# A change to a kernel

A Trainium2 kernel in raw Bass. Each change is traced through the code before it is run; then its result is given, and at the end why.

## The inputs

From the reference program:

~~~python
kernel_name = 'mk_decoder_preln_d4_seqx_r8_e7a077'
~~~

The reference program's inputs, by name, type and shape:

~~~text
x: float32 [8, 256, 128]
ctx_1024: float32 [8, 256, 128]
mask_Bx1xSxS2_ff0: float32 [8, 1, 256, 256]
L0_attn_w_attn: float32 [384, 128]
L0_attn_b_attn: float32 [384]
L0_attn_la_attn: float32 [32, 128]
L0_attn_lb_attn: float32 [384, 32]
L0_attn_w_proj: float32 [128, 128]
L0_attn_b_proj: float32 [128]
L0_attn_la_proj: float32 [32, 128]
L0_attn_lb_proj: float32 [128, 32]
L0_xattn_Wq: float32 [128, 128]
L0_xattn_bq: float32 [128]
L0_xattn_Wk: float32 [128, 128]
L0_xattn_bk: float32 [128]
L0_xattn_Wv: float32 [128, 128]
L0_xattn_bv: float32 [128]
L0_xattn_Wo: float32 [128, 128]
L0_xattn_bo: float32 [128]
L0_ffn_w_gate: int32 [384, 128]
L0_ffn_w_up: int32 [384, 128]
L0_ffn_w_down: int32 [128, 384]
L1_attn_Wq: float32 [128, 128]
L1_attn_Wk: float32 [128, 128]
L1_attn_Wv: float32 [128, 128]
L1_attn_Wo: float32 [128, 128]
L1_xattn_Wgq: float32 [64, 128]
L1_xattn_bgq: float32 [64]
L1_xattn_Wgk: float32 [64, 128]
L1_xattn_bgk: float32 [64]
L1_xattn_w_gate: float32 []
L1_xattn_b_gate: float32 []
L1_xattn_Wh: float32 [128, 128]
L1_xattn_bh: float32 [128]
L1_ffn_gate_w: float32 [8, 128]
L1_ffn_w1: float32 [8, 128, 512]
L1_ffn_w2: float32 [8, 512, 128]
L2_attn_Wq: float32 [128, 128]
L2_attn_Wk: float32 [128, 128]
L2_attn_Wv: float32 [128, 128]
L2_attn_Wo: float32 [128, 128]
L2_xattn_Wq: float32 [128, 128]
L2_xattn_Wk: float32 [128, 128]
L2_xattn_Wv: float32 [128, 128]
L2_ffn_gate_w: float32 [16, 128]
L2_ffn_w1: float32 [16, 128, 256]
L2_ffn_w2: float32 [16, 256, 128]
L3_xattn_wo_w: float32 [128, 128]
L3_xattn_wo_b: float32 [128]
L3_ffn_router_w: float32 [8, 128]
L3_ffn_expert_gate: float32 [8, 128, 256]
L3_ffn_expert_up: float32 [8, 128, 256]
L3_ffn_expert_down: float32 [8, 256, 128]
L3_ffn_shared_gate: float32 [128, 256]
L3_ffn_shared_up: float32 [128, 256]
L3_ffn_shared_down: float32 [256, 128]
~~~

## The kernel

This version passes the check below. Parts that the changes do not touch are left out, as marked.

~~~python
from contextlib import ExitStack
from dataclasses import dataclass
import numpy as np
import concourse.bass as bass
from concourse import mybir
# ... lines 6 to 11 stand in the diff
P = 128
B, S, D = 8, 256, 128
TPB = S // P
NT = B * TPB
H, HD = 16, 8
# ... lines 17 to 22 stand in the diff
        self.sem, self.n = sem, n
    def credit(self, eng):
        eng.sem_inc(self.sem, self.n)
# ... lines 26 to 29 left out
class Chain:
    def __init__(self, eng, count):
        self.eng, self.count, self.k, self.b = eng, count, 0, 0
    def batch(self, b):
        self.b, self.k = b, 0
    def step(self, ins):
        ins.then_inc(self.count.sem, 1)
        self.k += 1
        self.eng.wait_ge(self.count.sem, self.count.now(self.b, self.k))
# ... lines 39 to 52 left out
class Mem:
    def __init__(self, nc, ctx):
        def sb(name, shape, dt=F32):
            return ctx.enter_context(nc.sbuf_tensor(name, shape, dt))
        self.x = sb("x_resid", [P, NT, D])
        self.ctx = sb("ctx_nat", [P, NT, D])
        self.ctxT = sb("ctx_T", [P, NT * P])
        self.stats = sb("bn_stats", [P, TPB, 6])
        self.agg = sb("bn_aggr", [P, TPB, 2])
        self.mv = sb("mean_var", [P, NT, 2])
# ... lines 63 to 65 left out
        self.ident = sb("ident", [P, P])
        self.identb = sb("identb", [P, P], BF16)
# ... lines 68 to 75 left out
        def _(act):
            act.preload_act_table_set("natural_log_exp_and_others")
            nc.scalar.activation(mem.lnv[:], mem.mv[:, :, 1], ACT.Ln, bias=mem.eps[:]).then_inc(sem, 1)
            act.wait_ge(sem, 1)
            nc.scalar.activation(mem.rstd[:], mem.lnv[:], ACT.Exp, scale=-0.5).then_inc(sem, 1)
# ... lines 81 to 108 left out
def load_and_turn(nc, mem, w, dram):
    with ExitStack() as ctx:
        sems = ctx.enter_context(Semaphores(nc))
        def sb(name, shape, dt=F32):
            return ctx.enter_context(nc.sbuf_tensor(name, shape, dt))
        def sem(name):
            return sems(name)
# ... lines 116 to 127 left out
        gates = {"L1_ffn_gate_w": 8, "L2_ffn_gate_w": 16, "L3_ffn_router_w": 8}
        gate_nat = {n: sb("nat_" + n, [e, P]) for n, e in gates.items()}
        rings = 6
        psum = [ctx.enter_context(nc.psum_tensor(f"turn{i}", [P, P], F32)) for i in range(rings)]
        lora = ctx.enter_context(nc.psum_tensor("lora", [P, 4 * P], F32))
# ... lines 133 to 139 stand in the diff
        turns += [(lb_attn[:, j, :], lbT_attn[:, j * P:(j + 1) * P]) for j in range(3)]
# ... lines 141 to 143 left out
        turns += [(gate_nat[n][:], w[n][:]) for n in gates]
        turns += [(mem.ctx[:, t, :], mem.ctxT[:, t * P:(t + 1) * P]) for t in range(NT)]
# ... lines 146 to 176 left out
        late = [
# ... lines 178 to 181 left out
        with nc.Block() as block:
            @block.sync
            def _(sp):
                for dst, src in firsts:
                    sp.dma_start(dst, src).then_inc(first, 16)
                for dst, src in loads:
# ... lines 188 to 193 stand in the diff
                nc.gpsimd.iota(lane[:], pattern=[[0, P]], base=0, channel_multiplier=1).then_inc(lanes, 1)
                for dst in (mem.ident, mem.identb):
                    steps.step(nc.gpsimd.memset(dst[:], 0.0))
                    steps.step(nc.gpsimd.affine_select(out=dst[:], in_=dst[:], compare_op=ALU.not_equal, fill=1.0,
                                                       base=0, pattern=[[-1, P]], channel_multiplier=1))
# ... lines 199 to 215 left out
                for dst in (w["sel"][:],):
                    steps.step(nc.gpsimd.memset(dst, 0.0))
                    for off in (0, 32):
                        steps.step(nc.gpsimd.affine_select(out=dst, in_=dst, compare_op=ALU.not_equal, fill=1.0,
                                                           base=-off, pattern=[[-1, H], [0, P]], channel_multiplier=1))
                steps.step(nc.gpsimd.memset(w["rows"][:], 1.0))
                steps.step(nc.gpsimd.affine_select(out=w["rows"][:], in_=w["rows"][:], compare_op=ALU.is_ge, fill=0.0, base=0,
                                                   pattern=[[-HD, H]], channel_multiplier=1))
                steps.step(nc.gpsimd.affine_select(out=w["rows"][:], in_=w["rows"][:], compare_op=ALU.is_ge, fill=0.0,
                                                   base=HD - 1, pattern=[[HD, H]], channel_multiplier=-1))
                steps.step(nc.gpsimd.memset(w["neg_ones"][:], -1.0))
                steps.step(nc.gpsimd.memset(w["neg_tri"][:], -1.0))
                steps.step(nc.gpsimd.affine_select(out=w["neg_tri"][:], in_=w["neg_tri"][:], compare_op=ALU.is_ge,
                                                   fill=0.0, base=0, pattern=[[-1, P]], channel_multiplier=1))
                steps.step(nc.gpsimd.memset(w["ones"][:], 1.0))
                steps.step(nc.gpsimd.memset(w["earlier"][:], 1.0))
                steps.step(nc.gpsimd.affine_select(out=w["earlier"][:], in_=w["earlier"][:], compare_op=ALU.is_gt,
                                                   fill=0.0, base=0, pattern=[[1, P]], channel_multiplier=-1))
                steps.step(nc.gpsimd.memset(mem.ones_row[:], 1.0))
# ... lines 235 to 240 stand in the diff
                    for r in range(2):
                        at = w["place"][:, a, :].rearrange("p (j r e) -> p j r e", j=4, r=2)[:, :, r, 0:HD]
                        steps.step(nc.gpsimd.affine_select(out=at, in_=at, compare_op=ALU.not_equal, fill=1.0, base=-64 * a - 32 * r,
                                                           pattern=[[-HD, 4], [-1, HD]], channel_multiplier=1))
                steps.step(nc.gpsimd.memset(w["spread"][:], 0.0))
                at = w["spread"][:].rearrange("p (i e) -> p i e", e=16)
                steps.step(nc.gpsimd.affine_select(out=at, in_=at, compare_op=ALU.not_equal, fill=1.0, base=-HD,
                                                   pattern=[[-16, 8], [0, 16]], channel_multiplier=1))
# ... lines 249 to 266 left out
            def _(act):
                for i, (src, dst) in enumerate(turns):
                    if i % 2 == 0:
                        act.wait_ge(turned, i + 1)
                        nc.scalar.copy(dst, psum[i % rings][0:src.shape[1], 0:src.shape[0]]).then_inc(moved_act, 1)
            @block.vector
            def _(dve):
# ... lines 274 to 293 left out
                for i, (src, dst) in enumerate(turns):
                    if i % 2 == 1:
                        dve.wait_ge(turned, i + 1)
                        nc.vector.tensor_copy(dst, psum[i % rings][0:src.shape[1], 0:src.shape[0]]).then_inc(moved_dve, 1)
# ... lines 298 to 305 left out
                    steps.step(nc.vector.tensor_scalar(r[:, :, 0:HD // 2], a[:, :, HD // 2:HD], -1.0, None, ALU.mult))
                    steps.step(nc.vector.tensor_copy(r[:, :, HD // 2:HD], a[:, :, 0:HD // 2]))
# ... lines 308 to 313 stand in the diff
                steps.step(nc.vector.tensor_scalar(w["b_gate"][:], w["b_gate"][:], 0.5, None, ALU.mult))
# ... lines 315 to 334 left out
def quad_heads(nc, mem, w, name, *, wq, wk, wv, wo, wq_rot=None, wk_rot=None, bq=None, bk=None, bv=None, bo=None,
               cross=False, mask, scale, loads=()):
    KINDS = ((0, 0), (1, 0), (1, 1))
    SLOTS, ITEMS, SLOT = 6, 12, 32
    RING = 3
    SCORE_AT = ((0, 0), (2, 0), (2, 1), (2, 2), (0, 1), (0, 2))
    rope = wq_rot is not None
    biased = bo is not None
    with ExitStack() as ctx:
        sems = ctx.enter_context(Semaphores(nc))
        def sb(n, shape, dt=F32):
            return ctx.enter_context(nc.sbuf_tensor(f"{name}_{n}", shape, dt))
        def ps(n):
            return ctx.enter_context(nc.psum_tensor(f"{name}_{n}", [P, 512], F32))
        def sem(n):
            return sems(f"{name}_{n}")
        h = sb("h", [P, TPB, D])
        hT = sb("hT", [P, 2, S])
# ... lines 353 to 358 left out
        probs = sb("probs", [P, 2, 2, 3, 512])
# ... lines 360 to 363 left out
        psL = [ps(f"psL{i}") for i in range(RING)]
# ... lines 365 to 377 left out
        s_yT, s_out, s_x = sem("yT_ready"), sem("out_done"), sem("x_done")
        s_rq, s_rk = sem("q_roped"), sem("k_roped")
        chain = sem("dve_chain")
# ... lines 381 to 384 left out
                def _(sp):
                    for dst, src in loads:
                        sp.dma_start(dst, src).then_inc(w["late"], 16)
# ... lines 388 to 424 left out
                def warm(n):
                    for _ in range(n):
                        nc.tensor.matmul(psL[2][:], mem.identb[:], mem.identb[:].unsqueeze(1).to_broadcast([P, 4, P]), start=True, stop=True)
# ... lines 428 to 434 left out
                def turn(b):
                    pe.wait_ge(s_h, b + 1)
                    if b >= 1:
                        pe.wait_ge(s_v, b)
                    for t in range(TPB):
                        last = nc.tensor.transpose(psM[:, t * P:(t + 1) * P], h[:, t, :], mem.ident[:])
                    last.then_inc(s_turn, 1)
# ... lines 442 to 831 left out
def masked_heads(nc, mem, w, name, *, wo, bo, dram_mask, probs_at):
# ... lines 833 to 835 left out
    with ExitStack() as ctx:
        sems = ctx.enter_context(Semaphores(nc))
        def sb(n, shape, dt=F32):
            return ctx.enter_context(nc.sbuf_tensor(f"{name}_{n}", shape, dt))
        def ps(n):
            return ctx.enter_context(nc.psum_tensor(f"{name}_{n}", [P, 512], F32))
        def sem(n):
            return sems(f"{name}_{n}")
# ... lines 844 to 846 left out
        mrow, rest = sb("mask_rows", [P, 2, TPB, S]), sb("mask_rest", [P, TPB, S])
# ... lines 848 to 851 left out
        probs = probs_at.rearrange("p (f a k n) -> p f a k n", f=2, a=2, k=4)
# ... lines 853 to 855 left out
        psL = [ps(f"psL{i}") for i in range(RING)]
# ... lines 857 to 869 left out
        s_yT, s_out, s_x = sem("yT_ready"), sem("out_done"), sem("x_done")
        chain = sem("dve_chain")
        with nc.Block() as block:
            @block.sync
            def _(sp):
                for b in range(B):
                    if b >= 2:
                        sp.wait_ge(s_red, ITEMS * (b - 1))
                        sp.wait_ge(s_split, b - 1)
                    sp.dma_start(mrow[:, b % 2, :, :], dram_mask[b, 0, :, :].rearrange("(t p) k -> p t k", p=P)).then_inc(s_mask[b % 2], 16)
            @block.gpsimd
            def _(pool):
# ... lines 882 to 928 left out
                for b in range(2, B):
                    keys(b)
                    queries(b)
                    split(b)
                    keep_v(b)
            @block.tensor
            def _(pe):
                def warm(n):
                    for _ in range(n):
                        nc.tensor.matmul(psL[2][:], mem.identb[:], mem.identb[:].unsqueeze(1).to_broadcast([P, 4, P]), start=True, stop=True)
                def out_rows():
                    nc.tensor.matmul(psN[:, 0:D], mem.ones_row[0:1, 0:P], mem.bias[0:1, bo, :], start=True, stop=True)
                    for a in range(2):
                        last = nc.tensor.matmul(psN[:, (a + 1) * P:(a + 2) * P], w["place"][:, a, :], wo, start=True, stop=True)
                    last.then_inc(s_rows, 1)
                def turn(b):
                    pe.wait_ge(s_h, b + 1)
                    if b >= 1:
                        pe.wait_ge(s_hT, b)
                    for t in range(TPB):
                        last = nc.tensor.transpose(psM[:, t * P:(t + 1) * P], h[:, t, :], mem.ident[:])
                    last.then_inc(s_turn, 1)
# ... lines 951 to 1011 left out
                def turn_max(b):
                    pe.wait_ge(s_mx, b + 1)
                    if b >= 2:
                        pe.wait_ge(s_x, b - 1)
# ... lines 1016 to 1020 left out
                def spread_sums(b):
                    pe.wait_ge(s_raw, b + 1)
                    pe.wait_ge(s_nm, min(b + 2, B))
                    if b >= 1:
                        pe.wait_ge(s_x, b)
                    nc.tensor.matmul(psN[:], w["spread"][:], raw[:], start=True, stop=True).then_inc(s_den, 1)
                def project(b):
                    pe.wait_ge(s_yT, b + 1)
                    for t in range(TPB):
                        for a in range(2):
                            last = nc.tensor.matmul(psN[:, t * P:(t + 1) * P], yT[:, a, t * P:(t + 1) * P], wo_rows[:, a, :],
                                                    start=a == 0, stop=a == 1)
                    last.then_inc(s_out, 1)
                out_rows()
                warm(20)
                for b in range(2):
                    turn(b)
                    warm(4)
                warm(12)
                for k in range(4):
                    first_scores(k)
                    warm(10)
                turn_max(0)
                for m in range(SLOTS, SLOTS + 2):
                    free_score_banks(m)
                    for a in range(2):
                        score(m, a)
                for b in range(B):
                    for n in range(SLOTS):
                        m = SLOTS * (b + 1) + n + 2
                        i = ITEMS * b + 2 * n
                        ahead = m < SLOTS * B
# ... lines 1053 to 1232 left out
        sems = ctx.enter_context(Semaphores(nc))
        def sb(n, shape, dt=F32):
            return ctx.enter_context(nc.sbuf_tensor(f"{name}_{n}", shape, dt))
        def ps(n):
            return ctx.enter_context(nc.psum_tensor(f"{name}_{n}", [P, 512], F32))
        def sem(n):
            return sems(f"{name}_{n}")
        h = sb("h", [P, TPB, D])
        hT = sb("hT", [P, 2, S])
# ... lines 1242 to 1245 left out
        probs = probs_at.rearrange("p (f a k n) -> p f a k n", f=2, a=2, k=3)
        raw, rest, yT = sb("raw", [P, 2, S]), sb("rest", [P, 2, S]), sb("yT", [P, 2, S])
        wo_rows, wv_nat, wv_rows = sb("wo_rows", [P, 2, P]), sb("wv_nat", [P, P]), sb("wv_rows", [P, 2, P])
        psL = [ps(f"psL{i}") for i in range(6)]
# ... lines 1250 to 1258 left out
        s_raw, s_den, s_rest, s_yT, s_out, s_x = (sem("raw_ready"), sem("sums_spread"), sem("rest_ready"), sem("yT_ready"),
                                                  sem("out_done"), sem("x_done"))
        chain = sem("dve_chain")
# ... lines 1262 to 1299 left out
                def warm(n):
                    for _ in range(n):
                        nc.tensor.matmul(psL[5][:], mem.identb[:], mem.identb[:].unsqueeze(1).to_broadcast([P, 4, P]), start=True, stop=True)
# ... lines 1303 to 1610 left out
        sems = ctx.enter_context(Semaphores(nc))
        def sb(n, shape, dt=F32):
            return ctx.enter_context(nc.sbuf_tensor(f"{name}_{n}", shape, dt))
        def ps(n):
            return ctx.enter_context(nc.psum_tensor(f"{name}_{n}", [P, 512], F32))
        def sem(n):
            return sems(f"{name}_{n}")
        h, hT = sb("h", [P, HB, TPB, D]), sb("hT", [P, TB, S])
# ... lines 1619 to 1623 left out
        mx, neg, total, rec = sb("mx", [P, 2, TPB]), sb("neg", [P, 2, TPB]), sb("total", [P, 2, TPB]), sb("rec", [P, 2, TPB])
# ... lines 1625 to 1629 left out
        s_mid, s_h, s_turn, s_hT = sem("centred"), sem("h_ready"), sem("h_turned"), sem("hT_ready")
# ... lines 1631 to 1635 left out
        s_y, s_yt, s_yT, s_out, s_x = sem("y_ready"), sem("y_turned"), sem("yT_ready"), sem("out_done"), sem("x_done")
        s_bn, s_bias, s_bias_kept, s_biased = sem("stats_chain"), sem("bias_spread"), sem("bias_kept"), sem("x_biased")
# ... lines 1638 to 1646 left out
                def _(pool):
                    pool.wait_ge(s_bias_kept, 1)
                    for b in range(B):
                        pool.wait_ge(s_h, b + 1)
                        at = mem.x[:, b * TPB:(b + 1) * TPB, :]
                        nc.gpsimd.tensor_tensor(at, at, out_bias[:].unsqueeze(1).to_broadcast([P, TPB, D]), ALU.add).then_inc(s_biased, 1)
            @block.tensor
            def _(pe):
                def turn(b):
                    pe.wait_ge(s_h, b + 1)
                    if b >= 1:
                        pe.wait_ge(s_hT, b)
                    for t in range(TPB):
                        last = nc.tensor.transpose(psT[:, t * P:(t + 1) * P], h[:, b % HB, t, :], mem.ident[:])
                    last.then_inc(s_turn, 1)
# ... lines 1662 to 1817 left out
                def keep_y(b):
                    act.wait_ge(s_yt, b + 1)
                    if b >= 2:
                        act.wait_ge(s_out, b - 1)
                    nc.scalar.copy(yT[:, b % 2, :], psV[:, S:2 * S]).then_inc(s_yT, 1)
# ... lines 1823 to 1942 left out
def normalize_and_turn(nc, mem, w, name, hT, h_all=None, router=None):
    with ExitStack() as ctx:
        sems = ctx.enter_context(Semaphores(nc))
        def sb(n, shape, dt=F32):
            return ctx.enter_context(nc.sbuf_tensor(f"{name}_{n}", shape, dt))
        def count(n, k=1):
# ... lines 1949 to 1953 left out
        s_h, s_turned, s_hT, s_all, s_routed, s_logits = (count(n) for n in (
            "h_ready", "h_turned", "hT_ready", "hT_kept", "routed", "logits_kept"))
        chain = count("norm_chain", 1 + (h_all is not None))
# ... lines 1957 to 2021 left out
        sems = ctx.enter_context(Semaphores(nc))
        def count(n, k=1):
# ... lines 2024 to 2026 left out
        s_hs, s_turned, s_kept = count("scaled"), count("scaled_turned"), count("scaled_kept")
        with nc.Block() as block:
            @block.vector
            def _(dve):
                s_hs.credit(dve)
                with dve.Fori(0, B) as b:
                    dve.wait_ge(s_turned.sem, s_turned.before(b, 1))
                    nc.vector.tensor_tensor(hs[:], tile2(h_all, b), score[:, bass.ds(b * TPB, TPB)].unsqueeze(2).to_broadcast([P, TPB, D]),
                                            ALU.mult).then_inc(s_hs.sem, 1)
# ... lines 2036 to 2046 left out
            def _(act):
                s_kept.credit(act)
                with act.Fori(0, B) as b:
                    act.wait_ge(s_turned.sem, s_turned.now(b, 1))
                    mem.settle(act)
                    nc.scalar.copy(hsT[:, bass.ds(b * S, S)], psT[:, 0:S]).then_inc(s_kept.sem, 1)
def experts(nc, mem, w, name, members, func, gates=None, stats=True):
# ... lines 2054 to 2060 left out
        sems = ctx.enter_context(Semaphores(nc))
        def sb(n, shape, dt=F32):
            return ctx.enter_context(nc.sbuf_tensor(f"{name}_{n}", shape, dt))
        def ps(n):
            return [ctx.enter_context(nc.psum_tensor(f"{name}_{n}{i}", [P, 512], F32)) for i in range(2)]
        def count(n, k=1):
            return Count(sems(f"{name}_{n}"), k)
        hid = sb("hidden", [P, 2, chunks, S])
        act_out = sb("activated", [P, 2, 2, S]) if glu else None
        psG, psU, psY = ps("psG"), ps("psU") if glu else None, ps("psY")
        n_gates = gates.shape[2] if gates is not None else 1
        gate = sb("gate", [P, TPB, n_gates]) if gates is not None else None
        s_up, s_act, s_hid, s_down, s_add = (count("up_done", U), count("act_done", U), count("hidden_ready", U), count("down_done", J),
                                             count("added", J))
        if not glu:
            s_hid = s_act
        chain = count("dve_chain", 5 * stats + (gates is not None))
# ... lines 2078 to 2162 left out
def turn_and_route(nc, mem, w, name, gate, n, logits, hT=None, h_all=None):
    CHUNK = 4
    CHUNKS = NT // CHUNK
    with ExitStack() as ctx:
        sems = ctx.enter_context(Semaphores(nc))
        def sb(name_, shape, dt=F32):
            return ctx.enter_context(nc.sbuf_tensor(f"{name}_{name_}", shape, dt))
        def ps(name_):
            return ctx.enter_context(nc.psum_tensor(f"{name}_{name_}", [P, 512], F32))
        def sem(name_):
            return sems(f"{name}_{name_}")
# ... lines 2174 to 2176 left out
            hT = sb("hT", [P, NT * P])
        psT, psR = [ps(f"psT{i}") for i in range(CHUNKS)], ps("psR")
        s_rstd, s_mean, s_h, s_turned, s_hT, s_routed, s_logits = (sem(x) for x in (
            "scales", "centred", "h_ready", "h_turned", "hT_ready", "routed", "logits_kept"))
# ... lines 2181 to 2205 left out
                def turn(c):
                    pe.wait_ge(s_h, c + 1)
                    for t in range(CHUNK):
                        last = nc.tensor.transpose(psT[c][:, t * P:(t + 1) * P], h_all[:, c * CHUNK + t, :], mem.ident[:])
                    last.then_inc(s_turned, 1)
# ... lines 2211 to 2220 left out
        sems = ctx.enter_context(Semaphores(nc))
        def sb(n, shape, dt=F32):
            return ctx.enter_context(nc.sbuf_tensor(f"{name}_{n}", shape, dt))
        def sem(n):
            return sems(f"{name}_{n}")
        R = B * E
        mx, total = sb("mx", [P, NT, 1]), sb("total", [P, NT, 1])
        ex, ready = sb("exp", [P, NT, E]), sb("probs", [P, TPB, B, E])
        rows, left = sb("rows", [R, S]), [sb(f"left{i}", [R, S]) for i in range(2)]
# ... lines 2230 to 2233 left out
        chain, e_done, turned, back_turned = sem("chain"), sem("exp_done"), sem("rows_turned"), sem("marks_turned")
# ... lines 2235 to 2263 left out
            def _(act):
                act.wait_ge(chain, 2)
                nc.scalar.activation(ex[:], ex[:], ACT.Exp).then_inc(e_done, 1)
# ... lines 2267 to 2283 left out
def chosen_experts(nc, mem, w, name, h_all, place, place_rows, gate_rows, w1, w2, spread_at, E, keep):
    CHUNKS, PAIRS = w1.shape[2] // P, B // 2
    R = B * E
    with ExitStack() as ctx:
        sems = ctx.enter_context(Semaphores(nc))
        def sb(n, shape, dt=F32):
            return ctx.enter_context(nc.sbuf_tensor(f"{name}_{n}", shape, dt))
        def ps(n):
            return ctx.enter_context(nc.psum_tensor(f"{name}_{n}", [P, 512], F32))
        def sem(n):
            return sems(f"{name}_{n}")
        pick = sb("pick", [P, 2, TPB, E, keep])
        inner = sb("inner", [P, E, B * keep])
        hid, wide = sb("hidden", [P, 2, CHUNKS, B * keep]), sb("gates_wide", [P, 2, S])
        put = spread_at.rearrange("p (c e q) -> p c e q", c=PAIRS, e=E)
        psU, psY, psB, psX = ([ps(f"{n}{i}") for i in range(2)] for n in ("psU", "psY", "psB", "psX"))
        s_pick, s_in, s_inner = sem("picked"), sem("gathered"), sem("inner_ready")
        s_up, s_hid, s_down, s_y = sem("up_done"), sem("hidden_ready"), sem("down_done"), sem("y_ready")
        s_wide, s_gate, s_put, s_out, s_x, s_bn = sem("widened"), sem("gates_wide"), sem("put_ready"), sem("out_done"), sem("x_done"), sem("stats_done")
        with nc.Block() as block:
# ... lines 2304 to 2310 left out
                        last = nc.vector.tensor_tensor(pick[:, b % 2, t, :, :], at, w["count"][:].unsqueeze(1).to_broadcast([P, E, keep]),
                                                       ALU.is_equal)
# ... lines 2313 to 2318 left out
                def add(b):
                    dve.wait_ge(s_out, b + 1)
                    xb = mem.x[:, b * TPB:(b + 1) * TPB, :]
                    nc.vector.tensor_tensor(xb, xb, psX[b % 2][:, 0:S].rearrange("p (t d) -> p t d", t=TPB), ALU.add).then_inc(s_x, 1)
# ... lines 2323 to 2362 left out
                def up(e, c):
                    u = e * CHUNKS + c
                    if u >= 2:
                        pe.wait_ge(s_hid, u - 1)
                    nc.tensor.matmul(psU[u % 2][:], w1[:, e, c * P:(c + 1) * P], inner[:, e, :], start=True, stop=True).then_inc(s_up, 1)
# ... lines 2368 to 2403 left out
            def _(act):
                act.preload_act_table(ACT.Gelu)
                def keep_y(e):
                    act.wait_ge(s_down, e + 1)
                    nc.scalar.copy(inner[:, e, :], psY[e % 2][:]).then_inc(s_y, 1)
                def keep_gates(i):
# ... lines 2410 to 2412 left out
                    nc.scalar.copy(wide[:, i % 2, :], psB[i % 2][:, S:2 * S]).then_inc(s_gate, 1)
                for b in range(B):
                    act.wait_ge(s_in, b + 1)
                    nc.scalar.copy(inner[:, :, b * keep:(b + 1) * keep], psX[b % 2][:].rearrange("p (e k) -> p e k", e=E)).then_inc(s_inner, 1)
                for e in range(E):
                    for c in range(CHUNKS):
                        u = e * CHUNKS + c
                        act.wait_ge(s_up, u + 1)
                        if e >= 2:
                            act.wait_ge(s_down, e - 1)
                        nc.scalar.activation(hid[:, e % 2, c, :], psU[u % 2][:], ACT.Gelu).then_inc(s_hid, 1)
# ... lines 2424 to 2427 left out
def first_best(nc, steps, w, probs, best, equal, key, onehot, n):
    wide = [P, NT, n]
    steps.step(nc.vector.tensor_reduce(best, probs, AX.X, ALU.max))
    steps.step(nc.vector.tensor_tensor(equal, probs, best.to_broadcast(wide), ALU.is_equal))
    desc = w["desc"][:, 0:n].unsqueeze(1).to_broadcast(wide)
# ... lines 2433 to 2439 stand in the diff
            return ctx.enter_context(nc.sbuf_tensor(f"{name}_{n}", shape, dt))
        def sem(n):
            return sems(f"{name}_{n}")
# ... lines 2443 to 2460 stand in the diff
            def _(dve):
                steps = Chain(dve, Count(chain, 0))
# ... lines 2463 to 2486 stand in the diff
        def sb(n, shape, dt=F32):
            return ctx.enter_context(nc.sbuf_tensor(f"{name}_{n}", shape, dt))
        def sem(n):
            return sems(f"{name}_{n}")
        top, key, equal = sb("top", [P, NT, 1]), sb("key", [P, NT, 1]), sb("equal", [P, NT, E])
        chain, e_done = sem("chain"), sem("exp_done")
        with nc.Block() as block:
            @block.vector
            def _(dve):
                steps = Chain(dve, Count(chain, 0))
                first_best(nc, steps, w, logits[:], top[:], equal[:], key[:], gates[:], E)
                dve.wait_ge(e_done, 1)
                steps.step(nc.vector.tensor_scalar(score[:], score[:], 1.0, None, ALU.add))
                steps.step(nc.vector.reciprocal(score[:], score[:]))
            @block.scalar
            def _(act):
                act.wait_ge(chain, 1)
                nc.scalar.activation(score[:], top[:, :, 0], ACT.Exp, scale=-1.0).then_inc(e_done, 1)
def decoder(nc, dram, out):
    with ExitStack() as ctx:
        def sb(name, shape, dt=F32):
            return ctx.enter_context(nc.sbuf_tensor(name, shape, dt))
        mem = Mem(nc, ctx)
# ... lines 2510 to 2531 left out
        w["rows"] = sb("head_rows", [P, H])
# ... lines 2533 to 2535 left out
        w["neg_tri"], w["neg_ones"], w["ones"], w["earlier"] = (sb(n, [P, P]) for n in ("neg_tri", "neg_ones", "ones", "earlier"))
# ... lines 2537 to 2542 stand in the diff
        causal = Hidden(at, None, at, (at, None, at))
        trinity = Hidden(tb[:, 0, 0:P], tb[:, 1, 0:P], tb[:, 1, P:S], (tb[:, 0, 0:P], tb[:, 1, 0:P], tb[:, 1, P:S]))
        qk = float(HD) ** -0.5
# ... lines 2546 to 2550 left out
        with nc.sbuf_tensor("hT0", [P, NT * P], F32) as hT:
# ... lines 2552 to 2557 left out
        with nc.sbuf_tensor("h1", [P, NT, D], F32) as h_all, nc.sbuf_tensor("logits1", [P, NT, 8], F32) as logits, \
                nc.sbuf_tensor("place1", [P, TPB, B * 8], F32) as place, nc.sbuf_tensor("place_rows1", [B * 8, S], BF16) as place_rows, \
                nc.sbuf_tensor("gate_rows1", [B * 8, S], F32) as gate_rows:
            turn_and_route(nc, mem, w, "L1n", w["L1_ffn_gate_w"][:], 8, logits, h_all=h_all)
            choose_by_expert(nc, mem, w, "L1r", logits, place, place_rows, gate_rows, 8, keep)
            chosen_experts(nc, mem, w, "L1f", h_all, place, place_rows, gate_rows, w["L1_ffn_w1"], w["L1_ffn_w2"],
                           w["scores"][:, 0:(B // 2) * 8 * S], 8, keep)
# ... lines 2565 to 2576 stand in the diff
                nc.sbuf_tensor("h3", [P, NT, D], F32) as h_all, nc.sbuf_tensor("logits3", [P, NT, 8], F32) as logits, \
                nc.sbuf_tensor("gates3", [P, NT, 8], F32) as gates, nc.sbuf_tensor("score3", [P, NT], F32) as score:
            turn_and_route(nc, mem, w, "L3n", w["L3_ffn_router_w"][:], 8, logits, hT=hT, h_all=h_all)
            route_top1(nc, mem, w, "L3r", logits, gates, score, 8)
            turn_scaled(nc, mem, w, "L3s", h_all, score, hsT)
# ... lines 2582 to 2584 left out
        stored = ctx.enter_context(nc.semaphore("stored"))
        with nc.Block() as block:
            @block.sync
            def _(sp):
                sp.dma_start(out.rearrange("b (t p) d -> p (b t) d", p=P), mem.x[:]).then_inc(stored, 16)
                sp.wait_ge(stored, 16)
# ... lines 2591 to 2604 left out
    one = np.stack([np.cos(angle), np.sin(angle)], axis=1)
# ... lines 2606 to 2621 left out
~~~

## The check

Each version is built for the chip and then run in the instruction-level simulator with its race detector on. The run must end, and the outputs must be finite and agree with the reference within bounds. A version can fail by a data race, a semaphore race, a deadlock, NaN or inf, wrong values, a read of memory that it has not written, or a refusal by the build. The simulator fills memory that was never written with NaN and refuses most reads of bytes that still belong to an earlier tile. The race detector takes semaphore waits and drains, with what follows from them, as order. Queue order serves between TensorE's matmuls and transposes, except in the row-tile case below; on another engine it does not order a compute instruction's write after an earlier compute instruction's read, whatever the distance. It also counts as data races, when nothing orders them, two engines on one PSUM bank and 32-partition quadrant, reads included; two matmuls from different row tiles of one tiling mode into one bank and quadrant; and two Pool instructions in which different Q7 cores both read or both write the same 16 partitions, the cores being counted from each operand's start partition. A wait on an engine's compute instruction covers its earlier compute instructions. Most reads of SBUF or PSUM bytes last written under another tensor's name are refused, padding included.

## Change 1, to the kernel above

~~~diff
--- before.py
+++ after.py
@@ -6,6 +6,7 @@
 F32 = mybir.dt.float32
 BF16 = mybir.dt.bfloat16
 I32 = mybir.dt.int32
+U32 = mybir.dt.uint32
 ALU = mybir.AluOpType
 ACT = mybir.ActivationFunctionType
 AX = mybir.AxisListType
@@ -17,6 +18,7 @@
 VW = HD + 1
 BIG = -1.0e30
 LEAST = -3.0e38
+ROWS2 = 16 * 320 + 2 * B * S
 EPS = 1e-5
 class Count:
     def __init__(self, sem, n):
@@ -133,7 +135,7 @@
         loaded, first, casts = sem("weights_loaded"), sem("x_loaded"), sem("dequantized")
         built, turned, moved_act, moved_dve = sem("ident_built"), sem("turned"), sem("moved_by_act"), sem("moved_by_dve")
         lora_done, chain = sem("lora_done"), sem("prologue_chain")
-        lanes = sem("lanes")
+        lanes, zeros = sem("lanes"), sem("zeros_ready")
         lane, kind = sb("lane", [P, P], I32), sb("lane_kind", [P, 3, P], I32)
         slot = sb("lane_slot", [P, 2, P])
         turns = [(w_attn[:, j, :], w["L0_attn_w_attn"][:, j * P:(j + 1) * P]) for j in range(3)]
@@ -188,6 +190,9 @@
                     sp.dma_start(dst, src).then_inc(loaded, 16)
                 for dst, src in late:
                     sp.dma_start(dst, src).then_inc(w["late"], 16)
+                sp.wait_ge(zeros, 1)
+                sp.dma_start(w["packed"].rearrange("(a p) d -> p a d", p=P), w["zeros"][:].unsqueeze(1).to_broadcast([P, ROWS2 // P, D])
+                             ).then_inc(w["zeroed"], 16)
             @block.gpsimd
             def _(pool):
                 steps = Chain(pool, Count(built, 0))
@@ -235,6 +240,9 @@
                 steps.step(nc.gpsimd.memset(mem.eps[:], EPS))
                 steps.step(nc.gpsimd.iota(w["desc_int"][:], pattern=[[-1, 16]], base=16, channel_multiplier=0))
                 steps.step(nc.gpsimd.iota(w["count_int"][:], pattern=[[1, GN]], base=1, channel_multiplier=0))
+                steps.step(nc.gpsimd.iota(w["token_int"][:], pattern=[[B * S, 2], [P, NT]], base=0, channel_multiplier=1))
+                steps.step(nc.gpsimd.memset(w["zeros"][:], 0.0))
+                pool.sem_inc(zeros, 1)
                 steps.step(nc.gpsimd.memset(w["nm"][:], 0.0))
                 steps.step(nc.gpsimd.memset(w["place"][:], 0.0))
                 for a in range(2):
@@ -308,6 +316,7 @@
                 dve.wait_ge(built, w["built"])
                 steps.step(nc.vector.tensor_copy(w["desc"][:], w["desc_int"][:]))
                 steps.step(nc.vector.tensor_copy(w["count"][:], w["count_int"][:]))
+                steps.step(nc.vector.tensor_copy(w["token"][:], w["token_int"][:]))
                 steps.step(nc.vector.tensor_scalar(w["slot_int"][:], lane[:, 0:1], GN - 1, None, ALU.bitwise_and))
                 steps.step(nc.vector.tensor_scalar(w["slot_col"][:], w["slot_int"][:], 1.0, None, ALU.add))
                 steps.step(nc.vector.tensor_scalar(w["w_gate"][:], w["w_gate"][:], 0.5, None, ALU.mult))
@@ -2433,7 +2442,7 @@
     steps.step(nc.vector.tensor_tensor(equal, equal, desc, ALU.mult))
     steps.step(nc.vector.tensor_reduce(key, equal, AX.X, ALU.max))
     steps.step(nc.vector.tensor_tensor(onehot, desc, key.to_broadcast(wide), ALU.is_equal))
-def route_top2(nc, mem, w, name, logits, gates, E, capacity):
+def slots_of_two(nc, mem, w, name, logits, weight, slot, E, capacity, rows):
     with ExitStack() as ctx:
         sems = ctx.enter_context(Semaphores(nc))
         def sb(n, shape, dt=F32):
@@ -2443,18 +2452,19 @@
         wide = [P, NT, E]
         probs, rest, equal, count = sb("probs", wide), sb("rest", wide), sb("equal", wide), sb("count", wide)
         one = [sb(f"onehot{i}", wide) for i in range(2)]
-        val = [sb(f"val{i}", [P, NT, 1]) for i in range(2)]
-        key, total = sb("key", [P, NT, 1]), sb("total", [P, NT, 1])
+        val, key = [sb(f"val{i}", [P, NT, 1]) for i in range(2)], [sb(f"key{i}", [P, NT, 1]) for i in range(2)]
+        total, rank, at, fits = (sb(n, [P, NT, 1]) for n in ("total", "rank", "at", "fits"))
         ahead = sb("ahead", [P, NT, E])
         psR = ctx.enter_context(nc.psum_tensor(f"{name}_psR", [P, 2, NT, E], F32))
-        chain, e_done, ranked = sem("chain"), sem("exp_done"), sem("ranked")
+        chain, e_done, ranked, counted = sem("chain"), sem("exp_done"), sem("ranked"), sem("counted")
         with nc.Block() as block:
             @block.scalar
             def _(act):
+                act.preload_act_table_set("natural_log_exp_and_others")
                 nc.scalar.activation(probs[:], logits[:], ACT.Exp, scale=-1.0).then_inc(e_done, 1)
             @block.tensor
             def _(pe):
-                pe.wait_ge(chain, 14)
+                pe.wait_ge(counted, 1)
                 nc.tensor.matmul(psR[:, 0, :, :], w["earlier"][:], count[:], start=True, stop=True)
                 nc.tensor.matmul(psR[:, 1, :, :], w["ones"][:], count[:], start=True, stop=True).then_inc(ranked, 1)
             @block.vector
@@ -2463,24 +2473,181 @@
                 dve.wait_ge(e_done, 1)
                 steps.step(nc.vector.tensor_scalar(probs[:], probs[:], 1.0, None, ALU.add))
                 steps.step(nc.vector.reciprocal(probs[:], probs[:]))
-                first_best(nc, steps, w, probs[:], val[0][:], equal[:], key[:], one[0][:], E)
+                first_best(nc, steps, w, probs[:], val[0][:], equal[:], key[0][:], one[0][:], E)
                 steps.step(nc.vector.scalar_tensor_tensor(rest[:], one[0][:], -2.0, probs[:], ALU.mult, ALU.add))
-                first_best(nc, steps, w, rest[:], val[1][:], equal[:], key[:], one[1][:], E)
-                steps.step(nc.vector.tensor_tensor(count[:], one[0][:], one[1][:], ALU.add))
-                assert steps.k == 14
+                first_best(nc, steps, w, rest[:], val[1][:], equal[:], key[1][:], one[1][:], E)
+                nc.vector.tensor_tensor(count[:], one[0][:], one[1][:], ALU.add).then_inc(counted, 1)
                 steps.step(nc.vector.tensor_tensor(total[:], val[0][:], val[1][:], ALU.add))
                 steps.step(nc.vector.tensor_scalar(total[:], total[:], 1e-6, None, ALU.add))
                 steps.step(nc.vector.reciprocal(total[:], total[:]))
                 for i in range(2):
                     steps.step(nc.vector.tensor_tensor(val[i][:], val[i][:], total[:], ALU.mult))
-                    steps.step(nc.vector.tensor_tensor(one[i][:], one[i][:], val[i][:].to_broadcast(wide), ALU.mult))
-                steps.step(nc.vector.tensor_tensor(one[0][:], one[0][:], one[1][:], ALU.add))
                 dve.wait_ge(ranked, 1)
                 steps.step(nc.vector.memset(ahead[:], 0.0))
                 for t in range(1, NT):
                     steps.step(nc.vector.tensor_tensor(ahead[:, t, :], ahead[:, t - 1, :], psR[:, 1, t - 1, :], ALU.add))
                 steps.step(nc.vector.tensor_tensor(ahead[:], ahead[:], psR[:, 0, :, :], ALU.add))
-                steps.step(nc.vector.scalar_tensor_tensor(gates[:], ahead[:], float(capacity) - 0.5, one[0][:], ALU.is_lt, ALU.mult))
+                for i in range(2):
+                    steps.step(nc.vector.tensor_tensor(equal[:], ahead[:], one[i][:], ALU.mult))
+                    steps.step(nc.vector.tensor_reduce(rank[:], equal[:], AX.X, ALU.add))
+                    steps.step(nc.vector.tensor_scalar(fits[:], rank[:], float(capacity) - 0.5, None, ALU.is_lt))
+                    steps.step(nc.vector.tensor_tensor(weight[:, i, :], val[i][:, :, 0], fits[:, :, 0], ALU.mult))
+                    steps.step(nc.vector.scalar_tensor_tensor(at[:], key[i][:], -float(capacity), rank[:], ALU.mult, ALU.add))
+                    steps.step(nc.vector.tensor_tensor(at[:], at[:], w["token"][:, i, :].unsqueeze(2), ALU.subtract))
+                    steps.step(nc.vector.tensor_tensor(at[:], at[:], fits[:], ALU.mult))
+                    steps.step(nc.vector.tensor_tensor(at[:], at[:], w["token"][:, i, :].unsqueeze(2), ALU.add))
+                    steps.step(nc.vector.tensor_scalar(slot[:, i, :], at[:, :, 0], float(E * capacity), None, ALU.add))
+def slot_experts(nc, mem, w, name, h_all, weight, slot, w1, w2, packed, unpacked, E, capacity):
+    PAIRS, CHUNKS = E // 2, w1.shape[2] // P
+    TILES = 2 * capacity // P
+    UNITS = 2 * CHUNKS
+    with ExitStack() as ctx:
+        sems = ctx.enter_context(Semaphores(nc))
+        def sb(n, shape, dt=F32):
+            return ctx.enter_context(nc.sbuf_tensor(f"{name}_{n}", shape, dt))
+        def ps(n):
+            return ctx.enter_context(nc.psum_tensor(f"{name}_{n}", [P, 512], F32))
+        def sem(n):
+            return sems(f"{name}_{n}")
+        xe, xT = sb("rows", [P, 3, TILES, D]), sb("rowsT", [P, 2, 2 * capacity])
+        hid, y = sb("hidden", [P, 2, UNITS, capacity]), sb("y", [P, 2, TILES, D])
+        back_rows = sb("back_rows", [P, NT, 2, D])
+        psX, psU, psY = [ps(f"psX{i}") for i in range(2)], [ps(f"psU{i}") for i in range(3)], [ps(f"psY{i}") for i in range(2)]
+        s_scatter, s_load, s_store = sem("scattered"), [sem(f"rows_loaded{i}") for i in range(3)], [sem(f"y_stored{i}") for i in range(2)]
+        s_turned, s_xT, s_up, s_hid, s_down, s_y = (sem(n) for n in (
+            "rows_turned", "rowsT_ready", "up_done", "hidden_ready", "down_done", "y_ready"))
+        s_back = [sem(f"rows_back{b}") for b in range(B)]
+        s_x, s_bn, s_mid = sem("x_done"), sem("stats_done"), sem("first_added")
+        def rows_of(buffer, c):
+            return buffer[2 * capacity * c:2 * capacity * (c + 1), :].rearrange("(t p) d -> p t d", p=P)
+        with nc.Block() as block:
+            @block.gpsimd
+            def _(pool):
+                pool.wait_ge(w["zeroed"], 16)
+                for t in range(NT):
+                    for i in range(2):
+                        nc.gpsimd.indirect_dma_start(packed, bass.IndirectOffsetOnAxis(ap=slot[:, i, t:t + 1], axis=0),
+                                                     h_all[:, t, :], None).then_inc(s_scatter, 16)
+                for i in range(2):
+                    pool.wait_ge(s_store[i], 16 * (PAIRS // 2))
+                for t in range(NT):
+                    for i in range(2):
+                        nc.gpsimd.indirect_dma_start(back_rows[:, t, i, :], None, unpacked,
+                                                     bass.IndirectOffsetOnAxis(ap=slot[:, i, t:t + 1], axis=0)).then_inc(s_back[t // TPB], 16)
+            @block.sync
+            def _(sp):
+                def load(c):
+                    if c >= 3:
+                        sp.wait_ge(s_turned, c - 2)
+                    sp.dma_start(xe[:, c % 3, :, :], rows_of(packed, c)).then_inc(s_load[c % 3], 16)
+                sp.wait_ge(s_scatter, 16 * 2 * NT)
+                for c in range(3):
+                    load(c)
+                for c in range(PAIRS):
+                    sp.wait_ge(s_y, c + 1)
+                    sp.dma_start(rows_of(unpacked, c), y[:, c % 2, :, :]).then_inc(s_store[c % 2], 16)
+                    if c + 3 < PAIRS:
+                        load(c + 3)
+            @block.tensor
+            def _(pe):
+                def turn(c):
+                    pe.wait_ge(s_load[c % 3], 16 * (c // 3 + 1))
+                    if c >= 1:
+                        pe.wait_ge(s_xT, c)
+                    for t in range(TILES):
+                        last = nc.tensor.transpose(psX[t // 4][:, t % 4 * P:(t % 4 + 1) * P], xe[:, c % 3, t, :], mem.ident[:])
+                    last.then_inc(s_turned, 1)
+                def up(c):
+                    pe.wait_ge(s_xT, c + 1)
+                    for k in range(UNITS):
+                        u = UNITS * c + k
+                        j, f = divmod(k, CHUNKS)
+                        if u >= 3:
+                            pe.wait_ge(s_hid, u - 2)
+                        nc.tensor.matmul(psU[u % 3][:, 0:capacity], w1[:, 2 * c + j, f * P:(f + 1) * P],
+                                         xT[:, c % 2, j * capacity:(j + 1) * capacity], start=True, stop=True).then_inc(s_up, 1)
+                def down(c):
+                    pe.wait_ge(s_hid, UNITS * (c + 1))
+                    if c >= 1:
+                        pe.wait_ge(s_y, c)
+                    at = 0
+                    for t in range(TILES):
+                        if t == TILES // 2:
+                            for f in range(CHUNKS):
+                                for j in range(2):
+                                    rows = slice(64 * j, 64 * j + 64)
+                                    cut = slice(capacity - 64, capacity) if j == 0 else slice(0, 64)
+                                    nc.tensor.matmul(psY[1][rows, 0:D], hid[:, c % 2, j * CHUNKS + f, cut], w2[:, 2 * c + j, f, :],
+                                                     start=f == 0, stop=f == CHUNKS - 1, skip_group_check=True)
+                            continue
+                        j = t // (TILES // 2 + 1)
+                        first = t * P - j * capacity
+                        for f in range(CHUNKS):
+                            last = nc.tensor.matmul(psY[0][:, at * P:(at + 1) * P], hid[:, c % 2, j * CHUNKS + f, first:first + P],
+                                                    w2[:, 2 * c + j, f, :], start=f == 0, stop=f == CHUNKS - 1)
+                        at += 1
+                    last.then_inc(s_down, 1)
+                pe.wait_ge(w["late"], w["late_count"])
+                turn(0)
+                for c in range(PAIRS + 1):
+                    if c + 1 < PAIRS:
+                        turn(c + 1)
+                    if c < PAIRS:
+                        up(c)
+                    if c >= 1:
+                        down(c - 1)
+            @block.scalar
+            def _(act):
+                act.preload_act_table(ACT.Gelu)
+                for c in range(PAIRS):
+                    for k in range(UNITS):
+                        u = UNITS * c + k
+                        act.wait_ge(s_up, u + 1)
+                        if c >= 2:
+                            act.wait_ge(s_down, c - 1)
+                        nc.scalar.activation(hid[:, c % 2, k, :], psU[u % 3][:, 0:capacity], ACT.Gelu).then_inc(s_hid, 1)
+            @block.vector
+            def _(dve):
+                def keep_rows(c):
+                    dve.wait_ge(s_turned, c + 1)
+                    if c >= 2:
+                        dve.wait_ge(s_up, UNITS * (c - 1))
+                    nc.vector.tensor_copy(xT[:, c % 2, 0:4 * P], psX[0][:])
+                    nc.vector.tensor_copy(xT[:, c % 2, 4 * P:TILES * P], psX[1][:, 0:(TILES - 4) * P]).then_inc(s_xT, 1)
+                def keep_y(c):
+                    dve.wait_ge(s_down, c + 1)
+                    if c >= 2:
+                        dve.wait_ge(s_store[c % 2], 16 * (c // 2))
+                    half = TILES // 2
+                    nc.vector.tensor_copy(y[:, c % 2, 0:half, :], psY[0][:, 0:half * P].rearrange("p (t d) -> p t d", d=D))
+                    nc.vector.tensor_copy(y[:, c % 2, half + 1:TILES, :], psY[0][:, half * P:2 * half * P].rearrange("p (t d) -> p t d", d=D))
+                    nc.vector.tensor_copy(y[:, c % 2, half, :], psY[1][:, 0:D]).then_inc(s_y, 1)
+                def add(b):
+                    dve.wait_ge(s_back[b], 16 * 2 * TPB)
+                    for i in range(2):
+                        for t in range(b * TPB, (b + 1) * TPB):
+                            last = nc.vector.scalar_tensor_tensor(mem.x[:, t, :], back_rows[:, t, i, :], weight[:, i, t:t + 1], mem.x[:, t, :],
+                                                                  ALU.mult, ALU.add)
+                        last.then_inc(s_x, 1)
+                        dve.wait_ge(s_x, 2 * b + i + 1)
+                def stats(b):
+                    for t in range(TPB):
+                        last = nc.vector.bn_stats(mem.stats[:, t, :], mem.x[:, b * TPB + t, :])
+                    last.then_inc(s_bn, 1)
+                    dve.wait_ge(s_bn, 2 * b + 1)
+                    for t in range(TPB):
+                        last = nc.vector.bn_aggr(mem.mv[:, b * TPB + t, :], mem.stats[:, t, :])
+                    last.then_inc(s_bn, 1)
+                    dve.wait_ge(s_bn, 2 * b + 2)
+                keep_rows(0)
+                for c in range(PAIRS + 1):
+                    if c + 1 < PAIRS:
+                        keep_rows(c + 1)
+                    if c >= 1:
+                        keep_y(c - 1)
+                for b in range(B):
+                    add(b)
+                    stats(b)
 def route_top1(nc, mem, w, name, logits, gates, score, E):
     with ExitStack() as ctx:
         sems = ctx.enter_context(Semaphores(nc))
@@ -2537,6 +2704,9 @@
         w["count"], w["count_int"] = sb("count_from_one", [P, GN]), sb("count_int", [P, GN], I32)
         w["slot_col"], w["slot_int"] = sb("slot_column", [P, 1]), sb("slot_int", [P, 1], I32)
         w["desc"], w["desc_int"] = sb("desc", [P, 16]), sb("desc_int", [P, 16], I32)
+        w["token"], w["token_int"], w["zeros"] = sb("token", [P, 2, NT]), sb("token_int", [P, 2, NT], I32), sb("zeros", [P, D])
+        w["packed"], w["unpacked"] = (nc.dram_tensor(n, (ROWS2, D), F32, kind="Internal").ap() for n in ("packed_rows", "unpacked_rows"))
+        w["zeroed"] = ctx.enter_context(nc.semaphore("rows_zeroed"))
         w["late"] = ctx.enter_context(nc.semaphore("experts_loaded"))
         load_and_turn(nc, mem, w, dram)
         at, tb = w["causal"][:], w["trinity"]
@@ -2565,12 +2735,12 @@
         quad_heads(nc, mem, w, "L2a", wq=w["L2_attn_Wq"][:], wq_rot=w["L2_attn_Wq_rot"][:], wk=w["L2_attn_Wk"][:],
                    wk_rot=w["L2_attn_Wk_rot"][:], wv=w["L2_attn_Wv"][:], wo=w["L2_attn_Wo"][:], mask=causal, scale=qk, loads=last_experts(w, dram))
         lone_head(nc, mem, w, "L2x", "causal")
-        with nc.sbuf_tensor("hT2", [P, NT * P], F32) as hT, nc.sbuf_tensor("logits2", [P, NT, 16], F32) as logits, \
-                nc.sbuf_tensor("gates2", [P, NT, 16], F32) as gates:
-            turn_and_route(nc, mem, w, "L2n", w["L2_ffn_gate_w"][:], 16, logits, hT=hT)
-            route_top2(nc, mem, w, "L2r", logits, gates, 16, int(1.25 * B * S * 2 / 16))
-            experts(nc, mem, w, "L2f", [(hT, w["L2_ffn_w1"][:, e, :], None, w["L2_ffn_w2"][:, e, :, :], e) for e in range(16)],
-                    ACT.Gelu, gates)
+        capacity = int(1.25 * B * S * 2 / 16)
+        with nc.sbuf_tensor("h2", [P, NT, D], F32) as h_all, nc.sbuf_tensor("logits2", [P, NT, 16], F32) as logits, \
+                nc.sbuf_tensor("weight2", [P, 2, NT], F32) as weight, nc.sbuf_tensor("slot2", [P, 2, NT], U32) as slot:
+            turn_and_route(nc, mem, w, "L2n", w["L2_ffn_gate_w"][:], 16, logits, h_all=h_all)
+            slots_of_two(nc, mem, w, "L2r", logits, weight, slot, 16, capacity, ROWS2)
+            slot_experts(nc, mem, w, "L2f", h_all, weight, slot, w["L2_ffn_w1"], w["L2_ffn_w2"], w["packed"], w["unpacked"], 16, capacity)
         lone_head(nc, mem, w, "L3a", "dilated")
         masked_heads(nc, mem, w, "L3x", wo=w["L3_xattn_wo_w"][:], bo=3, dram_mask=dram["mask_Bx1xSxS2_ff0"], probs_at=w["scores"][:])
         with nc.sbuf_tensor("hT3", [P, NT * P], F32) as hT, nc.sbuf_tensor("hsT3", [P, NT * P], F32) as hsT, \
~~~

### Trace

1. The hunks, in order.
- `U32` is added, and `ROWS2 = 16 * 320 + 2 * B * S` = 5120 + 4096 = 9216.
- Prologue: semaphore `zeros`; an SP DMA writes `w["zeros"]` over `w["packed"]` and increments `w["zeroed"]`. Pool gains an iota into `token_int`, a memset of `zeros` and a `sem_inc`. DVE gains a copy into `token`.
- `route_top2` becomes `slots_of_two`: two `key` tiles, `rank`, `at`, `fits`, semaphore `counted`, outputs `weight` and `slot`.
- `slot_experts` is new: scatter to `packed`, expert matmuls, store to `unpacked`, gather, add and stats. It has 7 PSUM tensors.
- `decoder`: new SBUF tensors, two Internal DRAM tensors of (9216, 128), and the L2 call sequence.

2. Prologue. Each Pool `steps.step` waits for its own instruction, so `pool.sem_inc(zeros, 1)` follows the landed memset. SP's `sp.wait_ge(zeros, 1)` therefore orders its read of `zeros`. The destination "(a p) d -> p a d" has a = 9216/128 = 72, equal to `ROWS2 // P` in the broadcast source. That is 9216 row runs, 576 per engine over 16 engines, far below the 65,535 that the Trainium skill's DMA page allows. `pool.wait_ge(w["zeroed"], 16)` precedes the first scatter. `token_int` is read after `dve.wait_ge(built, w["built"])`; the line that sets that count is left out, and `count_int`, one step earlier, is read after the same wait.

3. Slot arithmetic. The token iota gives 2048*i + 128*t + p, range 0..4095. `desc` is 16 - e. For a choice that fits, `at` = -320*(16-e) + rank, and adding 5120 gives 320*e + rank, in 0..5119. For a choice that does not fit, `at` is multiplied by 0 and token is added back, so slot = 5120 + token, in 5120..9215. All values are exact in fp32 and below 9216, and no slot repeats: `count` counts each token once per expert and the two choices differ. No scatter index is duplicated or out of bounds.

4. `slots_of_two` order. The `count` add is not a chain step but increments `counted`; PE waits on it before reading `count`. Its inputs `one[0]`, `one[1]` were waited for and are not rewritten afterwards. The constant 14 went with its assert, and the wait moved to `counted`. `psR` is 2*16*16 fp32 = 2 KiB, one bank; the second matmul's start follows a finished group, so cleared bits harm nothing. DVE reads it after `ranked`. `key[0]` survives because `key[1]` is separate. Both scalings of `val` are waited steps. No fault here.

5. Could the pipeline deadlock? With 16 experts, PAIRS = 8 and TILES = 5. PE issues turn(0), turn(1), up(0), turn(2), up(1), down(0), turn(3). turn(2) needs `s_xT` 2, supplied by keep_rows(1). keep_rows(2) needs up(0), already issued. SP waits `s_y` 1 before load(3); that needs down(0), which precedes turn(3). At c=4, load(4) needs `s_y` 2 and down(1), ahead of turn(4). At the end, turn(7) uses load(7) issued after store 4; down(7) comes at c=8. Units of ACT for c=2 need `s_down` 1, and down(0) precedes up(2). There is no cycle.

6. Slot reuse. `xe` slot c%3 is reloaded after `s_turned` c-2, so turn(c-3) has ended. `xT` slot c%2 is rewritten after up(c-2) by `s_up`. `hid` waits down(c-2). `psU[u%3]` waits `s_hid` u-2, covering unit u-3. `y` slot c%2 waits the store of c-2. Each load and store semaphore has one DMA in flight. `s_scatter` is waited only at its total 512, and each `s_back[b]` at its total 64.

7. Are the split matmuls legal? Tile t=2 writes `psY[1]` rows 0:64 from columns 256:320 of j=0, and rows 64:128 from 0:64 of j=1. The contraction is 128, so these are column tiles in different quadrants, not different row tiles. The Trainium skill's PSUM page has first_mm clear only the quadrants written, so interleaving the two groups over f is safe. t=3 and t=4 take j=1 from 64 and 192. `keep_y` places columns 0:256 in y tiles 0,1 and 256:512 in tiles 3,4, with `psY[1]` in tile 2. PSUM use is 2+3+2 = 7 banks.

8. The tail. `add(b)` waits its gathers and waits between i=0 and i=1; `stats` waits before and after `bn_aggr`. Residual and statistics ordering closes with `dve.wait_ge(s_x, 2 * b + i + 1)` and the two `s_bn` waits.

9. Who writes every row the engines read? Packed rows for an under-filled expert are zero from the prologue DMA, so loads of rows 0..5119 are defined. Next, `unpacked`: stores go to `rows_of(unpacked, c)`, rows 640*c..640*c+639. c=0 writes 0..639, c=4 writes 2560..3199, c=7 writes 4480..5119. Nothing writes rows 5120..9215; the zeroing DMA names only `w["packed"]`.

10. Does the gather read those rows? `indirect_dma_start(back_rows..., unpacked, ... slot[:, i, t:t+1])` uses the same slots. A dropped choice gathers unpacked row 5120 + token, never written. Its `weight` is val*0 = 0, but 0 times the simulator's NaN is NaN in `mem.x`, so the zero weight does not protect it. The fault needs one `fits` of 0: some expert with more than 320 of 4096 choices, against a mean of 256. The inputs are not printed, so the overflow is likely but not proved; uneven router columns and shared residual components push loads apart beyond sampling noise.

11. Remaining doubt: the 32 scatters are unordered with each other, but their rows are disjoint by step 3. How the race detector bounds an indirect write is not visible.

12. Weighing: the on-chip order and banks hold. The exposed place is the gather of dropped choices from unwritten rows of `unpacked`, met if any expert overflows. The forecast is a read of memory never written, reported as such or as the NaN that it yields; a pass requires that no choice be dropped in the drawn inputs.

Verdict before the run: it reads memory that it has not written, or goes out of bounds (chance of passing: 40 in 100).

### Result

The version produced NaN or inf.

~~~text
NonfiniteError: unpacked_rows has 768 nan elements, 4.6875% of the runs that the gather moves
~~~

## Trying a fix

Steps 9 and 10 found this fault. In the message, 768 nan elements of `unpacked_rows` are six 128-element rows, 4.6875% of one 128-row gather: six dropped choices. The repair must write rows 5120..9215 of `unpacked` before the gather; the prologue already has the zeros.

~~~diff
--- before.py
+++ after.py
@@ -194,4 +194,6 @@
                 sp.dma_start(w["packed"].rearrange("(a p) d -> p a d", p=P), w["zeros"][:].unsqueeze(1).to_broadcast([P, ROWS2 // P, D])
                              ).then_inc(w["zeroed"], 16)
+                sp.dma_start(w["unpacked"][16 * 320:ROWS2, :].rearrange("(a p) d -> p a d", p=P),
+                             w["zeros"][:].unsqueeze(1).to_broadcast([P, 2 * B * S // P, D])).then_inc(w["zeroed"], 16)
             @block.gpsimd
             def _(pool):
@@ -2524,5 +2526,5 @@
             @block.gpsimd
             def _(pool):
-                pool.wait_ge(w["zeroed"], 16)
+                pool.wait_ge(w["zeroed"], 32)
                 for t in range(NT):
                     for i in range(2):
~~~

Rows 5120..9215 become finite zeros, so a dropped choice adds 0 times 0. The second DMA covers 32 times 128 rows and is disjoint from the expert stores. Both DMAs share `zeroed`, but only their total of 32 is waited for, before the scatters and hence the gathers. The new slice has an even split. The main risk is a value error or race in the tail that the NaN hid; a pass is likely. Chance of passing: 87 in 100.

The patched version passed the check.

The run confirms that zeros in rows 5120 to 9215 of `unpacked` end the NaN; the patched version was not run on a chip. The patch cures the fault and keeps the whole change. With the wait at 32 ahead of the scatters, those also wait for zeros that only the gathers need; a separate count waited for just before the gathers would keep that overlap. The two edits were tested only together.

## Why change 1 failed

The deciding rule is the check's: memory never written holds NaN, and the gather is stopped as soon as it moves such rows, before `add` multiplies by `weight`.

Before the change no dropped choice reached DRAM. `route_top2` set its gate to 0 through `ALU.is_lt` and `ALU.mult`, and `experts` was handed the whole tile `hT`, so that 0 would meet a computed value; the lines of `experts` that apply the gate are left out. Scattering and gathering by `slot` replaced this, and only the `packed` side of the spare rows was given a writer.

A chip would read whatever those DRAM bytes held. Weight 0 cancels finite leftovers but not NaN or inf, so harm there is unclear.

The trace in hindsight. The forecast was right. Steps 9 and 10 decided it and hold. Step 12's remark that a report might come as the NaN that the read yields matches the message; the stop falls at the gather, earlier than the `mem.x` product that step 10 described.

Step 10 rested on a guess about inputs that are not printed, that some expert exceeds 320 choices; the NaN rows settle that at least one expert overflows. The patched version shows no checker objection to the unordered scatters of step 11, which settles nothing about the chip. Step 2 rested on the left-out line that sets `w["built"]`.

To carry over. When a change routes dropped items to spare rows of a DRAM buffer and gathers with the same indices, check that every reachable row of the gathered buffer has a writer ordered before the gather, since a zero weight does not cancel NaN.
